# A change to a kernel

A Trainium2 kernel in raw Bass. Each change is traced through the code before it is run; then its result is given, and at the end why.

## The inputs

From the reference program:

~~~python
kernel_name = 'mk_sandwich_d2_jaxref_r4_b388b6'
~~~

The reference program's inputs, by name, type and shape:

~~~text
L0_attn_x: float32 [1, 4096, 256]
L0_attn_Wq: float32 [256, 256]
L0_attn_Wk: float32 [256, 256]
L0_attn_Wv: float32 [256, 256]
L0_attn_Wo: float32 [256, 256]
L0_attn_bo: float32 [256]
L0_ffn_W1: float32 [1024, 256]
L0_ffn_b1: float32 [1024]
L0_ffn_W2: float32 [256, 1024]
L0_ffn_b2: float32 [256]
L0_ffn_scale: float32 []
L1_attn_norm_w: float32 [2, 256]
L1_attn_in_proj_w: float32 [2, 1024, 256]
L1_attn_conv_w: float32 [2, 512, 4]
L1_attn_conv_b: float32 [2, 512]
L1_attn_x_proj_w: float32 [2, 48, 512]
L1_attn_dt_w: float32 [2, 512, 16]
L1_attn_dt_b: float32 [2, 512]
L1_attn_A_log: float32 [2, 512, 16]
L1_attn_Dp: float32 [2, 512]
L1_attn_out_w: float32 [2, 256, 512]
L1_ffn_W1: float32 [8, 256, 1024]
L1_ffn_b1: float32 [8, 1024]
L1_ffn_W2: float32 [8, 1024, 256]
L1_ffn_b2: float32 [8, 256]
L1_ffn_Wg: float32 [256, 8]
L1_ffn_bg: float32 [8]
~~~

## The kernel

This version passes the check below. Parts that the changes do not touch are left out, as marked.

~~~python
from contextlib import ExitStack
import concourse.bass as bass
from concourse import mybir
F32 = mybir.dt.float32
I32 = mybir.dt.int32
ALU = mybir.AluOpType
ACT = mybir.ActivationFunctionType
AX = mybir.AxisListType
P = 128
N = 4096
D = 256
KD = D // P
CH = 512
TPC = CH // P
NCH = N // CH
NT = N // P
# ... lines 17 to 20 left out
HID = 1024
# ... lines 22 to 26 left out
RANK = 16
TAPS = 4
SUB = 64
NSUB = CH // SUB
# ... lines 31 to 33 left out
NE = 8
SPARE = 2
class Net:
    def __init__(self, nc, ctx, dram, out):
        self.nc, self.ctx, self.dram, self.out = nc, ctx, dram, out
        self.x_all = self.sb(ctx, "x_res", [P, SPARE + NT, D])
# ... lines 40 to 43 left out
        self.carrier = ctx.enter_context(nc.semaphore("carrier"))
        self.own_pool = ctx.enter_context(nc.semaphore("own_pool"))
    def sb(self, ctx, name, shape, dt=F32):
        return ctx.enter_context(self.nc.sbuf_tensor(name, shape, dt))
    def banks(self, ctx, name):
        return [ctx.enter_context(self.nc.psum_tensor(f"{name}{i}", [P, 512], F32)) for i in range(8)]
    def own(self, name):
        self.sems.append(self.phase_ctx.enter_context(self.nc.semaphore(name)))
        return self.sems[-1]
    def sem(self, name):
        self.counts.append(self.own(name))
        return self.counts[-1]
    def start(self):
        with self.nc.Block() as block:
            @block.sync
            def _(sp):
                for count in self.counts:
                    sp.sem_inc(count, 1)
    def run(self, phase):
        with ExitStack() as self.phase_ctx:
            self.sems, self.counts = [], []
            phase(self)
            with self.nc.Block() as block:
                @block.sync
                def _(sp):
                    for used in self.sems:
                        sp.sem_clear(used)
# ... lines 71 to 79 left out
        last = nc.vector.bn_stats(st[:, j, :], t)
# ... lines 81 to 83 left out
        last = nc.vector.bn_aggr(mv[:, j, :], st[:, j, :])
    return last
def attention_phase(net):
    nc, dram, x = net.nc, net.dram, net.x
    with ExitStack() as ctx:
# ... lines 89 to 94 left out
        mv = net.sb(ctx, "a_mv", [P, TPC, 2])
        rstd = net.sb(ctx, "a_rstd", [P, TPC])
        xn = net.sb(ctx, "a_xn", [P, TPC, D])
# ... lines 98 to 106 left out
        update = net.sb(ctx, "a_update", [P, HEADS, VE])
        den = net.sb(ctx, "a_den", [P, HEADS])
        rden = net.sb(ctx, "a_rden", [P, HEADS])
        att = net.sb(ctx, "a_att", [P, D])
        attT = net.sb(ctx, "a_attT", [P, KD, P])
        z = net.sb(ctx, "a_z", [P, TPC, D])
        zn = net.sb(ctx, "a_zn", [P, TPC, D])
# ... lines 114 to 120 stand in the diff
        xT_psum, xT_done = net.sem("a_xT_psum"), net.sem("a_xT_done")
        qk_psum, qk_exp, phi_done = net.sem("a_qk_psum"), net.sem("a_qk_exp"), net.sem("a_phi_done")
        qh_dve, qh_act, qh_pool = net.sem("a_qh_dve"), net.sem("a_qh_act"), net.sem("a_qh_pool")
        update_done = net.sem("a_update_done")
        kv_psum, v_done, kt_exp, kt_done = (net.sem("a_kv_psum"), net.sem("a_v_done"),
                                            net.sem("a_kt_exp"), net.sem("a_kt_done"))
        s_psum, probs_done = net.sem("a_s_psum"), net.sem("a_probs_done")
        o_psum, u_psum, state_done = net.sem("a_o_psum"), net.sem("a_u_psum"), net.sem("a_state_done")
        att_done, attT_psum, attT_done = net.sem("a_att_done"), net.sem("a_attT_psum"), net.sem("a_attT_done")
        z_psum, z_stats, z_rstd = net.sem("a_z_psum"), net.sem("a_z_stats"), net.sem("a_z_rstd")
        net.start()
        with nc.Block() as block:
            @block.sync
            def _(sp):
                sp.dma_start(wqkv[:], dram["wqkv"]).then_inc(loaded, 16)
                sp.dma_start(wo[:], dram["wo"]).then_inc(loaded, 16)
# ... lines 137 to 147 stand in the diff
                pool.wait_ge(loaded, LOADS)
                def head(i):
                    pool.wait_ge(x_stats, 1 + i + 1)
                    inverse_root(net, pool, rstd[:], mv[:, :, 1]).then_inc(x_rstd, 1)
                def chunk(i, last_chunk):
                    pool.wait_ge(phi_done, 1 + i * 4 + 2)
                    pool.sem_inc(net.carrier, 1)
                    for h in range(ACT_HEADS, HEADS):
                        last = nc.gpsimd.tensor_scalar(qh[:, h, :], phi[:, 1, :],
                                                       head_rows[:, h % 8:h % 8 + 1], None, ALU.mult)
                    last.then_inc(qh_pool, 1)
                    if not last_chunk:
                        head(i + 1)
                    pool.wait_ge(z_stats, 1 + i + 1)
                    inverse_root(net, pool, rstd[:], mv[:, :, 1]).then_inc(z_rstd, 1)
# ... lines 163 to 167 left out
            def _(dve):
# ... lines 169 to 171 left out
                def head(i, own):
                    tiles = [x[:, i * TPC + j, :] for j in range(TPC)]
# ... lines 174 to 179 left out
                def chunk(i, last_chunk):
# ... lines 181 to 251 left out
            def _(act):
# ... lines 253 to 256 left out
                def chunk(i, last_chunk):
# ... lines 258 to 305 left out
            def _(pe):
# ... lines 307 to 314 left out
                def chunk(i, last_chunk):
# ... lines 316 to 382 left out
def ffn_phase(net):
    nc, dram, x = net.nc, net.dram, net.x
    RANK1 = 4
    with ExitStack() as ctx:
# ... lines 387 to 393 left out
        mv = net.sb(ctx, "f_mv", [P, TPC, 2])
        rstd = net.sb(ctx, "f_rstd", [P, TPC])
        xn = net.sb(ctx, "f_xn", [P, TPC, D])
# ... lines 397 to 400 left out
        B = net.banks(ctx, "f_bank")
        loaded, tok_done = net.own("f_loaded"), net.own("f_tok_done")
        own_dve = net.own("f_own_dve")
# ... lines 404 to 406 left out
        x_stats, x_rstd, xn_done = net.sem("f_x_stats"), net.sem("f_x_rstd"), net.sem("f_xn_done")
        xT_psum, xT_done = net.sem("f_xT_psum"), net.sem("f_xT_done")
# ... lines 409 to 413 left out
        with nc.Block() as block:
            @block.sync
            def _(sp):
                sp.dma_start(w1[:], dram["f_w1"]).then_inc(loaded, 16)
                sp.dma_start(w2[:], dram["f_w2"]).then_inc(loaded, 16)
                sp.dma_start(b1[:], dram["f_b1"]).then_inc(loaded, 16)
                sp.dma_start(b2[:], dram["f_b2"].partition_broadcast(P)).then_inc(loaded, 16)
                sp.dma_start(scale[:], dram["f_scale"].partition_broadcast(P)).then_inc(loaded, 16)
                sp.wait_ge(first_done, 1 + 1)
                for r in range(4 * RANK1):
                    sp.dma_start(tok[:, r, :], xn[1 + r:2 + r, 0, :]).then_inc(tok_done, 16)
            @block.gpsimd
            def _(pool):
                pool.wait_ge(first_stats, 1 + 1)
                inverse_root(net, pool, rstd[:, 0:1], mv[:, 0:1, 1]).then_inc(first_rstd, 1)
                def head(i):
                    pool.wait_ge(x_stats, 1 + i + 1)
                    inverse_root(net, pool, rstd[:], mv[:, :, 1]).then_inc(x_rstd, 1)
                def tail(i):
                    pool.wait_ge(z_stats, 1 + i + 1)
                    inverse_root(net, pool, rstd[:], mv[:, :, 1]).then_inc(z_rstd, 1)
                head(0)
                with pool.Fori(0, NCH - 1) as i:
                    head(i + 1)
                    tail(i)
                tail(NCH - 1)
            @block.vector
            def _(dve):
# ... lines 442 to 458 left out
                def head(i):
                    dve.sem_clear(own_dve)
                    tiles = [x[:, i * TPC + j, :] for j in range(TPC)]
# ... lines 462 to 491 left out
            def _(act):
                act.wait_ge(loaded, LOADS)
                def head(i):
                    act.wait_ge(xT_psum, 1 + i * TPC + TPC)
                    for k in range(KD):
                        nc.scalar.copy(xT[:, k, :], B[k][:]).then_inc(xT_done, 1)
                def hidden(i):
                    for m in range(KH):
                        act.wait_ge(h_psum, 1 + i * KH + m + 1)
                        if m == 0:
                            act.wait_ge(z_psum, 1 + i * TPC)
                        nc.scalar.activation(h[:, m, :], B[2 + m % 4][:], ACT.Gelu, bias=b1[:, m:m + 1]
                                             ).then_inc(h_done, 1)
                head(0)
                with act.Fori(0, NCH - 1) as i:
                    hidden(i)
                    head(i + 1)
                hidden(NCH - 1)
            @block.tensor
            def _(pe):
# ... lines 512 to 518 left out
                for m in range(KH):
                    r, half = m // 2, m % 2
                    for i in range(RANK1):
                        col = (m % 2) * D + i * (D // 4)
# ... lines 523 to 559 left out
TM = CM // P
assert TM == SPARE
NCM = N // CM
NSUB = CM // SUB
BETA = 0.6
RING, LEAD, OFF, NG = 4, 2, 10, 2
def mamba_phase(net, layer, xm):
    nc = net.nc
    dram = net.dram
    nm = lambda t: f"m{layer}_{t}"
    with ExitStack() as ctx:
        sb = lambda t, shape, dt=F32: net.sb(ctx, nm(t), shape, dt)
# ... lines 572 to 576 left out
        rstd, ssq, mean = sb("rstd", [P, TM]), sb("ssq", [P, TM]), sb("mean", [P, TM])
# ... lines 578 to 583 left out
        xp, low = small[0:RANK + 2 * NS, :], small[2 * NS:2 * NS + RANK + 1, :]
# ... lines 585 to 603 left out
        c_rows = nc.dram_tensor(nm("c_rows"), (2, NS, CM), F32, kind="Internal").ap()
# ... lines 605 to 618 left out
        with nc.Block() as block:
            @block.sync
            def _(sp):
# ... lines 622 to 634 left out
                def spread(c, par, g):
                    group = c * (NS // NG) + g
                    sp.wait_ge(s["hc_done"], 1 + AHEAD + (group - 1) * NG)
                    slot = g % 2
                    rows = c_rows[par, g * NG:(g + 1) * NG].rearrange("n t -> (n t)")
                    sp.dma_start(Cb[:, slot].rearrange("p n t -> p (n t)"), rows.partition_broadcast(P)
                                 ).then_inc(s[f"c_spread{slot}"], 16)
                def keep(q, par):
                    sp.wait_ge(s["xp_done"], 1 + q + 1)
                    sp.dma_start(c_rows[par], small[NS:2 * NS, :]).then_inc(s["c_kept"], 16)
                    sp.wait_ge(s["c_kept"], 1 + 16 * (q + 1))
                def place_rows(par, to, of, odd):
                    rows = slice(odd * SUB, (odd + 1) * SUB)
# ... lines 648 to 658 left out
                def place_u(q, par):
                    sp.wait_ge(s["ulo_done"], 1 + q * TM + TM)
                    for odd in range(2):
                        rows = slice(odd * SUB, (odd + 1) * SUB)
# ... lines 663 to 808 left out
            def _(dve):
# ... lines 810 to 828 left out
                def after(ins):
                    own[0] += 1
                    ins.then_inc(s["own_dve"], 1)
                    dve.wait_ge(s["own_dve"], own[0])
                def restart():
                    dve.sem_clear(s["own_dve"])
# ... lines 835 to 919 left out
            def _(act):
# ... lines 921 to 931 left out
                def head(q, par, at):
                    tiles = [xm[:, (q + 1) * TM + j, :] for j in range(TM)]
# ... lines 934 to 1207 left out
    net.parked = nc.dram_tensor("parked", (N, D), F32, kind="Internal").ap().rearrange("(n p) d -> p n d", p=P)
# ... lines 1209 to 1211 left out
def normalise_all(net, ctx, tag, parked, back):
    nc, x = net.nc, net.x
    st, mv = net.sb(ctx, tag + "st", [P, NT, 6]), net.sb(ctx, tag + "mv", [P, NT, 2])
    var, rstd, half = net.sb(ctx, tag + "var", [P, NT]), net.sb(ctx, tag + "rstd", [P, NT]), net.sb(ctx, tag + "half", [P, NT])
    tmp = net.sb(ctx, tag + "tmp", [P, 2, TPC, D])
    residual = net.sb(ctx, tag + "residual", [P, NT, D]) if back else None
    stats, root, own, done = net.sem(tag + "stats"), net.sem(tag + "root"), net.own(tag + "own"), net.sem(tag + "done")
    moved = net.own(tag + "moved")
    net.start()
    with nc.Block() as block:
        @block.sync
        def _(sp):
            if back:
                sp.dma_start(residual[:], parked).then_inc(moved, 16)
            else:
                sp.dma_start(parked, x).then_inc(moved, 16)
            sp.wait_ge(moved, 16)
        @block.gpsimd
        def _(pool):
            nc.gpsimd.memset(half[:], -0.5).then_inc(root, 1)
            if not back:
                nc.gpsimd.memset(net.x_all[:, 0:SPARE, :], 0.0)
            pool.wait_ge(root, 1 + 1)
            pool.wait_ge(stats, 1 + 1)
            nc.gpsimd.tensor_scalar(var[:], mv[:, :, 1], EPS, None, ALU.add).then_inc(root, 1)
            pool.wait_ge(root, 1 + 2)
            nc.gpsimd.tensor_tensor(rstd[:], var[:], half[:], ALU.pow).then_inc(root, 1)
            if back:
                pool.wait_ge(moved, 16)
                for i in range(NCH):
                    pool.wait_ge(done, 1 + i + 1)
                    tiles = slice(i * TPC, (i + 1) * TPC)
                    nc.gpsimd.tensor_tensor(x[:, tiles, :], residual[:, tiles, :], tmp[:, i % 2], ALU.add
                                            ).then_inc(root, 1)
        @block.vector
        def _(dve):
            layer_norm_stats(nc, dve, [x[:, j, :] for j in range(NT)], st, mv, own, 0).then_inc(stats, 1)
            dve.wait_ge(root, 1 + 3)
            dve.wait_ge(moved, 16)
            for i in range(NT):
                if back and i % TPC == 0 and i >= 2 * TPC:
                    dve.wait_ge(root, 1 + 3 + i // TPC - 1)
                to = tmp[:, i // TPC % 2, i % TPC, :] if back else x[:, i, :]
                last = nc.vector.tensor_scalar(to, x[:, i, :], mv[:, i, 0:1], rstd[:, i:i + 1],
                                               ALU.subtract, ALU.mult)
                if i % TPC == TPC - 1:
                    last.then_inc(done, 1)
def stream_in(net, parked):
    with ExitStack() as ctx:
        normalise_all(net, ctx, "si_", parked, False)
SLOT = 2 * P
NSLOT = NT + NE
# ... lines 1264 to 1307 stand in the diff
        wg, bg = sb("wg", [P, KD, NE]), sb("bg", [P, NE])
        residual, xn = sb("residual", [P, 2, TPC, D]), sb("xn", [P, 2, TPC, D])
        st, mv, shift = sb("st", [P, TPC, 6]), sb("mv", [P, 2, TPC, 2]), sb("shift", [P, 2, TPC])
        rstd = sb("rstd", [P, 2, TPC])
# ... lines 1312 to 1322 stand in the diff
        net.start()
        with nc.Block() as block:
            @block.sync
            def _(sp):
                sp.dma_start(wg[:], dram["e_wg"]).then_inc(s["loaded"], 16)
                sp.dma_start(bg[:], dram["e_bg"].partition_broadcast(P)).then_inc(s["loaded"], 16)
                for c in range(NCH):
                    if c >= 2:
                        sp.wait_ge(s["sum_done"], 1 + c - 1)
                    sp.dma_start(residual[:, c % 2], chunk(net.parked, c)).then_inc(s[f"back{c % 2}"], 16)
                    load(sp, c)
            @block.gpsimd
            def _(pool):
                def root(c):
# ... lines 1337 to 1341 left out
                    inverse_root(net, pool, rstd[:, c % 2], mv[:, c % 2, :, 1]).then_inc(s["root"], 1)
                def add(c):
                    pool.wait_ge(s["normal"], 1 + c + 1)
                    pool.wait_ge(s[f"back{c % 2}"], 16 * (c // 2 + 1))
                    nc.gpsimd.tensor_tensor(chunk(x, c), chunk(x, c), residual[:, c % 2], ALU.add).then_inc(s["sum_done"], 1)
                def root2(c):
                    pool.wait_ge(s["stats2"], 1 + c + 1)
                    pool.wait_ge(s["root"], 1 + min(c + 2, NCH))
                    pool.wait_ge(s["root2"], 1 + c)
# ... lines 1351 to 1361 stand in the diff
                def first(c):
                    if c >= 1:
                        dve.wait_ge(s["stats"], 1 + c)
# ... lines 1365 to 1373 left out
                def shifts(c):
                    dve.wait_ge(s["root"], 1 + c + 1)
                    nc.vector.scalar_tensor_tensor(shift[:, c % 2, :], mv[:, c % 2, :, 0], -1.0, rstd[:, c % 2, :],
                                                   ALU.mult, ALU.mult).then_inc(s["shift_done"], 1)
                def second(c):
# ... lines 1379 to 1384 left out
                    for j in range(TPC):
                        last = nc.vector.bn_aggr(mv2[:, c * TPC + j, :], st2[:, j, :])
                    last.then_inc(s["stats2"], 1)
                def rows(c):
# ... lines 1389 to 1394 stand in the diff
                def logits(c):
                    dve.wait_ge(s["g_psum"], 1 + c + 1)
                    nc.vector.tensor_tensor(chunk(gate, c), B[2 + c % 2][:, 0:TPC * NE].rearrange("p (j e) -> p j e", e=NE),
                                            bg[:].unsqueeze(1).broadcast_to([P, TPC, NE]), ALU.add).then_inc(s["g_done"], 1)
                first(0)
                first(1)
                shifts(0)
                for c in range(NCH):
                    if c + 1 < NCH:
                        shifts(c + 1)
# ... lines 1405 to 1411 stand in the diff
                logits(NCH - 1)
            @block.scalar
            def _(act):
# ... lines 1415 to 1420 left out
                def turned(c):
                    act.wait_ge(s["xT_psum"], 1 + c + 1)
                    act.wait_ge(s["g_psum"], 1 + c)
                    for k in range(KD):
                        nc.scalar.copy(xT[:, k, :], B[k][:]).then_inc(s["xT_done"], 1)
# ... lines 1426 to 1434 left out
            def _(pe):
                pe.wait_ge(s["loaded"], 32)
                for c in range(NCH):
                    pe.wait_ge(s["xT_done"], 1 + c * KD)
                    for j, t in enumerate(tiles_of(c)):
                        pe.wait_ge(s["xn_done"], 1 + t + 1)
# ... lines 1441 to 1443 left out
                    last.then_inc(s["xT_psum"], 1)
                    pe.wait_ge(s["xT_done"], 1 + (c + 1) * KD)
                    if c >= 2:
                        pe.wait_ge(s["g_done"], 1 + c - 1)
                    for j in range(TPC):
                        for k in range(KD):
# ... lines 1450 to 1459 stand in the diff
        top1, top2, col = (sb(t, [P, NT]) for t in ("top1", "top2", "col"))
        chosen, total, upto_tile, keep_on, where = (sb(t, [P, NE, NT]) for t in (
            "chosen", "total", "upto_tile", "keep_on", "where"))
# ... lines 1463 to 1470 stand in the diff
        net.start()
# ... lines 1472 to 1480 stand in the diff
                nc.gpsimd.memset(one_e[:], 1.0)
# ... lines 1482 to 1490 stand in the diff
                    own[0] += 1
                    ins.then_inc(s["own_dve"], 1)
                    dve.wait_ge(s["own_dve"], own[0])
                V = nc.vector
                after(V.tensor_reduce(top1[:], gate[:], AX.X, ALU.max))
                V.tensor_tensor(gate[:], gate[:], over(top1), ALU.subtract).then_inc(s["exp_in"], 1)
                dve.wait_ge(s["exp_out"], 1 + 1)
# ... lines 1498 to 1509 left out
                V.tensor_tensor(turned(chosen), one1[:], one2[:], ALU.add).then_inc(s["chosen_done"], 1)
                V.tensor_tensor(top2[:], top2[:], top1[:], ALU.subtract).then_inc(s["pair_in"], 1)
                dve.wait_ge(s["pair_out"], 1 + 1)
# ... lines 1513 to 1516 left out
                dve.wait_ge(s["count_psum"], 1 + 1)
# ... lines 1518 to 1522 left out
                after(V.tensor_tensor_scan(ends[:], one_e[:], tiles[:], 0.0, ALU.mult, ALU.add))
                after(V.tensor_tensor(tiles[:], ends[:], tiles[:], ALU.subtract))
                after(V.tensor_scalar(tiles[:], tiles[:], float(SLOT), -1.0, ALU.mult, ALU.add))
                after(V.tensor_tensor(flat(where), flat(upto_tile), flat(total), ALU.subtract))
                after(V.tensor_tensor(flat(where), flat(where), B[0][:, 0:NE * NT], ALU.add))
# ... lines 1528 to 1594 stand in the diff
    with ExitStack() as ctx:
        sb = lambda t, shape, dt=F32: net.sb(ctx, "x_" + t, shape, dt)
        b1, b2 = sb("b1", [P, NE * KH]), sb("b2", [P, NE, D])
        x_in = sb("x_in", [P, 2, T2, D])
        xhi, xlo = sb("xhi", [P, 2, KD, SLOT], BF16), sb("xlo", [P, 2, KD, SLOT], BF16)
        h = sb("h", [P, 2, 2, SLOT])
        hhi, hlo = sb("hhi", [P, 2, KH, SLOT], BF16), sb("hlo", [P, 2, KH, SLOT], BF16)
# ... lines 1602 to 1609 stand in the diff
        flat = lambda t: t.rearrange("p a b -> p (a b)")
        def rounds(engine, body):
            body(0, True, False)
            with engine.Fori(1, PAIRS - 1) as i:
                body(i, False, False)
            body(PAIRS - 1, False, True)
        def expert(engine, k):
            return engine.value_load(tile_expert[0:1, bass.ts(k, 1)], min_val=0, max_val=NE - 1)
        net.start()
        with nc.Block() as block:
            @block.sync
# ... lines 1621 to 1651 stand in the diff
                    for k in range(KD):
                        for t in range(T2):
                            last = nc.tensor.transpose(XB[par][:, (k * T2 + t) * P:(k * T2 + t + 1) * P],
                                                       x_in[:, par, t, k * P:(k + 1) * P], net.ident[:])
                    last.then_inc(s[f"xT_psum{par}"], 1)
                def layer1(i, par, e, first):
                    pe.wait_ge(s[f"xlo_done{par}"], 1 + i + 1)
                    for g in range(GROUPS):
# ... lines 1660 to 1663 left out
                        pe.sem_inc(net.carrier, 1)
# ... lines 1665 to 1684 left out
                def body(i, first, last_round):
                    e = [expert(pe, i * 2 + par) for par in range(2)]
                    for par in range(2):
                        layer1(i, par, e[par], first)
                        if not last_round:
                            turn(i + 1, par, False)
                    for par in range(2):
                        layer2(i, par, e[par], first)
# ... lines 1693 to 1696 left out
            def _(act):
                act.wait_ge(s["loaded"], 32)
                def part(i, par):
# ... lines 1700 to 1703 left out
                def body(i, first, last_round):
# ... lines 1705 to 1725 left out
            def _(dve):
                dve.wait_ge(s["loaded"], 32)
                def part(i, par):
# ... lines 1729 to 1732 left out
                def body(i, first, last_round):
                    e = [expert(dve, i * 2 + par) for par in range(2)]
                    for par in range(2):
                        for g in range(GROUPS):
                            rows = (slice(None), par, slice(2 * g, 2 * g + 2))
# ... lines 1738 to 1740 left out
                            dve.sem_inc(net.carrier, 1)
                            nc.vector.tensor_copy(hhi[rows], h[:, g % 2]).then_inc(s[f"hhi_done{par}"], 1)
                            dve.wait_ge(s[f"hhi_done{par}"], 1 + i * GROUPS + g + 1)
                            dve.sem_inc(net.carrier, 1)
                            nc.vector.tensor_tensor(hlo[rows], h[:, g % 2], hhi[rows], ALU.subtract
                                                    ).then_inc(s[f"hlo_done{par}"], 1)
                        if not last_round:
                            part(i + 1, par)
# ... lines 1749 to 1755 stand in the diff
                                                ).then_inc(s[f"y_done{par}"], 1)
# ... lines 1757 to 1765 stand in the diff
        st, mv, rstd = net.sb(ctx, "q_st", [P, TPC, 6]), net.sb(ctx, "q_mv", [P, 2, TPC, 2]), net.sb(ctx, "q_rstd", [P, 2, TPC])
        z_first, z_sum, z_parts, z_stats, z_rstd, z_norm, x_done = (net.sem("q_" + t) for t in (
            "z_first", "z_sum", "z_parts", "z_stats", "z_rstd", "z_norm", "x_done"))
# ... lines 1769 to 1778 stand in the diff
                    sp.dma_start(out_rows[:, tiles, :], x[:, tiles, :]).then_inc(stored, 16)
# ... lines 1780 to 1806 stand in the diff
                        last = nc.vector.tensor_scalar(z[:, par, j, :], got[:, c * TPC + j, 0, :],
                                                       share[:, c * TPC + j, 0:1], None, ALU.mult)
                    last.then_inc(z_first, 1)
# ... lines 1810 to 1823 left out
                def result(c):
# ... lines 1825 to 1831 left out
                    tiles = x[:, c * TPC:(c + 1) * TPC, :]
                    nc.vector.tensor_tensor(tiles, tiles, z[:, par], ALU.add).then_inc(x_done, 1)
# ... lines 1834 to 1836 left out
                    result(c - 1)
                result(NCH - 1)
def build(nc, dram, out, phases):
# ... lines 1840 to 1846 stand in the diff
                nc.gpsimd.memset(net.half[:], -0.5)
                nc.gpsimd.memset(net.x_all[:, 0:SPARE, :], 0.0)
            @block.sync
            def _(sp):
                sp.dma_start(net.x, dram["x"].rearrange("(n p) d -> p n d", p=P)).then_inc(stored, 16)
                sp.dma_start(net.ident[:], dram["ident"]).then_inc(stored, 16)
                sp.wait_ge(stored, 32)
# ... lines 1854 to 1858 left out
def layout(a):
    import numpy as np
    def rows(w):
        return np.ascontiguousarray(w.reshape(-1, P, w.shape[-1]).transpose(1, 0, 2))
    def col(v):
# ... lines 1864 to 1905 left out
    d |= {
        "e_w1": np.ascontiguousarray(a["L1_ffn_W1"].reshape(NE, KD, P, HID).transpose(0, 2, 1, 3)),
        "e_b1": np.ascontiguousarray(a["L1_ffn_b1"].reshape(NE, KH, P).transpose(2, 0, 1)),
        "e_w2": np.ascontiguousarray(a["L1_ffn_W2"].reshape(NE, KH, P, D).transpose(0, 2, 1, 3)),
        "e_b2": a["L1_ffn_b2"],
        "e_wg": rows(a["L1_ffn_Wg"]),
        "e_bg": a["L1_ffn_bg"],
# ... lines 1913 to 1918 stand in the diff
def kernel(**inputs):
    from concourse import bacc
    from concourse.bass_utils import run_bass_kernel_spmd
    arrays = layout(inputs)
    nc = bacc.Bacc("TRN2", target_bir_lowering=False, num_devices=1)
    dram = {name: nc.dram_tensor(f"in_{name}", a.shape, mybir.dt.from_np(a.dtype), kind="ExternalInput").ap()
# ... lines 1925 to 1929 left out
~~~

## The check

Each version is built for the chip and then run in the instruction-level simulator with its race detector on. The run must end, and the outputs must be finite and agree with the reference within bounds. A version can fail by a data race, a semaphore race, a deadlock, NaN or inf, wrong values, a read of memory that it has not written, or a refusal by the build. The simulator fills memory that was never written with NaN and refuses most reads of bytes that still belong to an earlier tile.

## Change 1, to the kernel above

~~~diff
--- before.py
+++ after.py
@@ -114,7 +114,7 @@
         B = net.banks(ctx, "a_bank")
         HG = HEADS // 4
         DVE_HEADS, ACT_HEADS = 9, 13
-        loaded, zeroed = net.own("a_loaded"), net.own("a_zeroed")
+        loaded = net.own("a_loaded")
         ones_set = net.sem("a_ones_set")
         own_dve, own_act = net.own("a_own_dve"), net.own("a_own_act")
         x_stats, x_rstd, xn_done = net.sem("a_x_stats"), net.sem("a_x_rstd"), net.sem("a_xn_done")
@@ -137,11 +137,6 @@
                 sp.dma_start(bo[:], dram["bo"].partition_broadcast(P)).then_inc(loaded, 16)
                 sp.dma_start(causal[:], dram["causal"]).then_inc(loaded, 16)
                 sp.dma_start(head_rows[:], dram["head_rows"]).then_inc(loaded, 16)
-                sp.wait_ge(loaded, 5 * 16)
-                filled = net.slots_x.rearrange("(i p r) d -> i p r d", p=P, r=SPARE)
-                for i in range(NSLOT * SLOT // (P * SPARE)):
-                    sp.dma_start(filled[i], net.x_all[:, 0:SPARE, :]).then_inc(zeroed, 16)
-                sp.wait_ge(zeroed, NSLOT * SLOT // (P * SPARE) * 16)
             LOADS = 5 * 16
             @block.gpsimd
             def _(pool):
@@ -1264,44 +1259,47 @@
 WB = (KD * HID + KH * D) // P
 IDX = mybir.dt.int32
 EARLY = NE
-def expert_weights(net, ctx, tag, whi, wlo, pieces):
+ROUND = 12582912.0
+def expert_weights(net, ctx, tag, whi, wlo, pieces, split):
     dram = net.dram
-    W1 = KD * HID
-    stage = net.sb(ctx, tag + "stage", [P, 2, W1])
-    loaded = [net.own(f"{tag}weights{par}") for par in range(2)]
+    W1 = KD * HID // split
+    RINGW = 2 * split
+    stage = net.sb(ctx, tag + "stage", [P, RINGW, W1])
+    loaded = [net.own(f"{tag}weights{at}") for at in range(RINGW)]
     hi_done, lo_done = net.sem(tag + "hi_done"), net.sem(tag + "lo_done")
-    cols = lambda i: slice(pieces[i] * W1, (pieces[i] + 1) * W1)
+    cols = lambda i: slice((pieces[0] * split + i) * W1, (pieces[0] * split + i + 1) * W1)
     def load(sp, i):
-        if i >= 2:
-            sp.wait_ge(lo_done, 1 + i - 1)
-        of = dram[("e_w1", "e_w2")[pieces[i] % 2]][pieces[i] // 2]
-        sp.dma_start(stage[:, i % 2, :], of.rearrange("p a b -> p (a b)")).then_inc(loaded[i % 2], 16)
+        if i >= RINGW:
+            sp.wait_ge(lo_done, 1 + i - RINGW + 1)
+        piece, part = pieces[i // split], i % split
+        of = dram[("e_w1", "e_w2")[piece % 2]][piece // 2].rearrange("p a b -> p (a b)")
+        sp.dma_start(stage[:, i % RINGW, :], of[:, part * W1:(part + 1) * W1]).then_inc(loaded[i % RINGW], 16)
     def high(act, i):
-        act.wait_ge(loaded[i % 2], (i // 2 + 1) * 16)
-        net.nc.scalar.copy(whi[:, cols(i)], stage[:, i % 2, :]).then_inc(hi_done, 1)
-    def low(dve, i):
-        dve.wait_ge(hi_done, 1 + i + 1)
-        net.nc.vector.tensor_tensor(wlo[:, cols(i)], stage[:, i % 2, :], whi[:, cols(i)], ALU.subtract).then_inc(lo_done, 1)
+        act.wait_ge(loaded[i % RINGW], (i // RINGW + 1) * 16)
+        net.nc.scalar.copy(whi[:, cols(i)], stage[:, i % RINGW, :]).then_inc(hi_done, 1)
+    def low(engine, ops, i):
+        engine.wait_ge(hi_done, 1 + i + 1)
+        ops.tensor_tensor(wlo[:, cols(i)], stage[:, i % RINGW, :], whi[:, cols(i)], ALU.subtract).then_inc(lo_done, 1)
     return load, high, low
 def moe_phases(net):
     nc = net.nc
-    slots_x = net.slots_x
-    slots_y = nc.dram_tensor("slots_y", (NSLOT * SLOT, D), F32, kind="Internal").ap()
+    xn_rows = nc.dram_tensor("xn_rows", (N, D), F32, kind="Internal").ap()
+    y_rows = nc.dram_tensor("y_rows", (2 * N + 1, D), F32, kind="Internal").ap()
     with ExitStack() as ctx:
         keep = lambda s, shape, dt=F32: net.sb(ctx, "r_" + s, shape, dt)
         mv, rstd = keep("mv", [P, NT, 2]), keep("rstd", [P, NT])
         gate, share = keep("gate", [P, NT, NE]), keep("share", [P, NT, 2])
-        slot = keep("slot", [P, NT, 2], IDX)
+        from_row = keep("from_row", [P, 2 * NSLOT], IDX)
+        to_row = keep("to_row", [P, 2 * NSLOT], IDX)
         tile_expert = keep("tile_expert", [P, NSLOT], IDX)
         with ExitStack() as weights:
             whi = net.sb(weights, "r_whi", [P, NE * WB * P], BF16)
             wlo = net.sb(weights, "r_wlo", [P, NE * WB * P], BF16)
-            net.run(lambda n: moe_gate(n, mv, rstd, gate, whi, wlo))
-            net.run(lambda n: moe_route(n, gate, share, slot, tile_expert))
-            net.run(lambda n: moe_scatter(n, mv, rstd, slot, slots_x, whi, wlo))
-            net.run(lambda n: moe_experts(n, tile_expert, whi, wlo, slots_x, slots_y))
-        net.run(lambda n: moe_combine(n, share, slot, slots_y))
-def moe_gate(net, mv2, rstd2, gate, whi, wlo):
+            net.run(lambda n: moe_gate(n, mv, rstd, gate, xn_rows, whi, wlo))
+            net.run(lambda n: moe_route(n, gate, share, from_row, to_row, tile_expert, whi, wlo))
+            net.run(lambda n: moe_experts(n, tile_expert, whi, wlo, from_row, to_row, xn_rows, y_rows))
+        net.run(lambda n: moe_combine(n, share, y_rows))
+def moe_gate(net, mv2, rstd2, gate, xn_rows, whi, wlo):
     nc, dram, x = net.nc, net.dram, net.x
     with ExitStack() as ctx:
         sb = lambda s, shape, dt=F32: net.sb(ctx, "g_" + s, shape, dt)
@@ -1312,11 +1310,12 @@
         st2 = sb("st2", [P, TPC, 6])
         xT = sb("xT", [P, KD, CH])
         B = net.banks(ctx, "g_bank")
-        s = {n: net.own("g_" + n) for n in ("loaded", "back0", "back1")}
+        s = {n: net.own("g_" + n) for n in ("loaded", "back0", "back1", "kept0", "kept1")}
         s.update({n: net.sem("g_" + n) for n in (
             "parts stats root shift_done normal sum_done parts2 stats2 root2 xn_done "
             "xT_psum xT_done g_psum g_done").split()})
-        load, high, low = expert_weights(net, ctx, "g_", whi, wlo, range(EARLY))
+        load, high, low = expert_weights(net, ctx, "g_", whi, wlo, range(EARLY), 1)
+        rows_of = xn_rows.rearrange("(n p) d -> p n d", p=P)
         tiles_of = lambda c: range(c * TPC, (c + 1) * TPC)
         chunk = lambda t, c: t[:, c * TPC:(c + 1) * TPC, :]
         chunk2 = lambda t, c: t[:, c * TPC:(c + 1) * TPC]
@@ -1351,11 +1350,19 @@
                     inverse_root(net, pool, chunk2(rstd2, c), chunk(mv2, c)[:, :, 1]).then_inc(s["root2"], 1)
                 root(0)
                 root(1)
+                def keep(c):
+                    pool.wait_ge(s["xn_done"], 1 + (c + 1) * TPC)
+                    nc.gpsimd.dma_start(chunk(rows_of, c), xn[:, c % 2]).then_inc(s[f"kept{c % 2}"], 16)
                 for c in range(NCH):
                     add(c)
                     root2(c)
                     if c + 2 < NCH:
                         root(c + 2)
+                    if c >= 1:
+                        keep(c - 1)
+                keep(NCH - 1)
+                for par in range(2):
+                    pool.wait_ge(s[f"kept{par}"], NCH // 2 * 16)
             @block.vector
             def _(dve):
                 dve.wait_ge(s["loaded"], 32)
@@ -1389,6 +1396,7 @@
                     dve.wait_ge(s["root2"], 1 + c + 1)
                     if c >= 2:
                         dve.wait_ge(s["xT_psum"], 1 + c - 1)
+                        dve.wait_ge(s[f"kept{c % 2}"], c // 2 * 16)
                     for j, t in enumerate(tiles_of(c)):
                         nc.vector.tensor_scalar(xn[:, c % 2, j, :], x[:, t, :], mv2[:, t, 0:1], rstd2[:, t:t + 1],
                                                 ALU.subtract, ALU.mult).then_inc(s["xn_done"], 1)
@@ -1405,7 +1413,7 @@
                     second(c)
                     if c + 2 < NCH:
                         first(c + 2)
-                    low(dve, c)
+                    low(dve, nc.vector, c)
                     rows(c)
                     if c >= 1:
                         logits(c - 1)
@@ -1450,10 +1458,15 @@
                             last = nc.tensor.matmul(B[2 + c % 2][:, j * NE:(j + 1) * NE], xT[:, k, j * P:(j + 1) * P],
                                                     wg[:, k, :], start=(k == 0), stop=(k == KD - 1))
                     last.then_inc(s["g_psum"], 1)
-def moe_route(net, gate, share, slot, tile_expert):
+def moe_route(net, gate, share, from_row, to_row, tile_expert, whi, wlo):
     nc, dram = net.nc, net.dram
+    GROUP, PAIRS, ROWS = 4, 2 * NT, 2 * NSLOT
     with ExitStack() as ctx:
         sb = lambda s, shape, dt=F32: net.sb(ctx, "o_" + s, shape, dt)
+        lane, code = sb("lane", [P, P]), sb("code", [P, NT, 2])
+        sent_to, group_no, lane_no = (sb(t, [P, NT, 2]) for t in ("sent_to", "group_no", "lane_no"))
+        in_lane, in_group = sb("in_lane", [P, 2, GROUP, P]), sb("in_group", [P, 2, GROUP, ROWS])
+        table, less1, less2 = (sb(t, [P, ROWS]) for t in ("table", "less1", "less2"))
         rank, bound, tile_no = sb("rank", [P, NE]), sb("bound", [P, NT]), sb("tile_no", [P, NSLOT])
         upto, ones = sb("upto", [P, P]), sb("ones", [P, P])
         one1, one2, tmp = (sb(t, [P, NT, NE]) for t in ("one1", "one2", "tmp"))
@@ -1463,8 +1476,10 @@
         tiles, ends, one_e = sb("tiles", [P, NE]), sb("ends", [P, NE]), sb("one_e", [P, NE])
         passed, number = sb("passed", [P, NSLOT, NE]), sb("number", [P, NSLOT])
         B = net.banks(ctx, "o_bank")
-        names = "loaded own_dve setup exp_in exp_out pair_in pair_out chosen_done count_psum".split()
+        names = "loaded own_dve setup exp_in exp_out pair_in pair_out chosen_done count_psum one_hot placed".split()
         s = {n: (net.own if n in ("loaded", "own_dve") else net.sem)("o_" + n) for n in names}
+        load, high, low = expert_weights(net, ctx, "o_", whi, wlo, range(EARLY, 2 * NE), 2)
+        UNITS = 2 * (2 * NE - EARLY)
         over = lambda t: t[:].unsqueeze(2).broadcast_to([P, NT, NE])
         flat = lambda t: t[:].rearrange("p e i -> p (e i)")
         turned = lambda t: t[:].rearrange("p e i -> p i e")
@@ -1472,9 +1487,12 @@
         with nc.Block() as block:
             @block.sync
             def _(sp):
-                for t, key in ((rank, "rank"), (bound, "bound"), (tile_no, "tile_no")):
+                for t, key in ((rank, "rank"), (bound, "bound"), (tile_no, "tile_no"), (lane, "lane")):
                     sp.dma_start(t[:], dram[key].partition_broadcast(P)).then_inc(s["loaded"], 16)
                 sp.dma_start(upto[:], dram["causal"]).then_inc(s["loaded"], 16)
+                sp.dma_start(code[:], dram["code"]).then_inc(s["loaded"], 16)
+                for i in range(UNITS):
+                    load(sp, i)
             @block.gpsimd
             def _(pool):
                 nc.gpsimd.memset(ones[:], 1.0)
@@ -1482,9 +1500,11 @@
                 nc.gpsimd.memset(keep_on[:], 1.0).then_inc(s["setup"], 1)
                 pool.wait_ge(s["setup"], 1 + 1)
                 nc.gpsimd.memset(keep_on[:, :, 0:1], 0.0).then_inc(s["setup"], 1)
+                for i in range(UNITS):
+                    low(pool, nc.gpsimd, i)
             @block.vector
             def _(dve):
-                dve.wait_ge(s["loaded"], 64)
+                dve.wait_ge(s["loaded"], 96)
                 dve.wait_ge(s["setup"], 1 + 2)
                 own = [0]
                 def after(ins):
@@ -1528,67 +1548,60 @@
                 after(V.tensor_tensor(where[:], where[:], tiles[:].unsqueeze(2).broadcast_to([P, NE, NT]), ALU.add))
                 for i, one in enumerate((one1, one2)):
                     after(V.tensor_tensor(tmp[:], one[:], turned(where), ALU.mult))
-                    after(V.tensor_reduce(col[:], tmp[:], AX.X, ALU.add))
-                    after(V.tensor_copy(slot[:, :, i], col[:]))
+                    after(V.tensor_reduce(sent_to[:, :, i], tmp[:], AX.X, ALU.add))
+                after(V.tensor_scalar(group_no[:], sent_to[:], -(P - 1) / 2.0, 1.0 / P, ALU.add, ALU.mult))
+                after(V.tensor_scalar(group_no[:], group_no[:], ROUND, None, ALU.add))
+                after(V.tensor_scalar(group_no[:], group_no[:], ROUND, None, ALU.subtract))
+                after(V.scalar_tensor_tensor(lane_no[:], group_no[:], -float(P), sent_to[:], ALU.mult, ALU.add))
+                pairs = lambda t: t[:].rearrange("p n i -> p (n i)")
+                for q in range(PAIRS // GROUP):
+                    if q >= 2:
+                        dve.wait_ge(s["placed"], 1 + q - 1)
+                    of = slice(q * GROUP, (q + 1) * GROUP)
+                    for a in range(GROUP):
+                        at = q * GROUP + a
+                        V.tensor_scalar(in_lane[:, q % 2, a, :], lane[:], pairs(lane_no)[:, at:at + 1],
+                                        pairs(code)[:, at:at + 1], ALU.is_equal, ALU.mult)
+                    V.tensor_tensor(in_group[:, q % 2], lane[:, 0:ROWS].unsqueeze(1).broadcast_to([P, GROUP, ROWS]),
+                                    pairs(group_no)[:, of].unsqueeze(2).broadcast_to([P, GROUP, ROWS]), ALU.is_equal
+                                    ).then_inc(s["one_hot"], 1)
                 after(V.tensor_tensor(passed[:], ends[:].unsqueeze(1).broadcast_to([P, NSLOT, NE]),
                                       tile_no[:].unsqueeze(2).broadcast_to([P, NSLOT, NE]), ALU.is_le))
                 after(V.tensor_reduce(number[:], passed[:], AX.X, ALU.add))
                 after(V.tensor_scalar(number[:], number[:], float(NE - 1), None, ALU.min))
                 after(V.tensor_copy(tile_expert[:], number[:]))
+                dve.wait_ge(s["placed"], 1 + PAIRS // GROUP)
+                after(V.tensor_scalar(table[:], B[2][:, 0:ROWS], float(2 * N), None, ALU.add))
+                V.tensor_scalar(less1[:], table[:], float(N), -float(N), ALU.is_ge, ALU.mult)
+                after(V.tensor_scalar(less2[:], table[:], float(2 * N), -float(N), ALU.is_ge, ALU.mult))
+                V.tensor_copy(to_row[:], table[:])
+                after(V.tensor_tensor(less1[:], less1[:], less2[:], ALU.add))
+                after(V.tensor_tensor(table[:], table[:], less1[:], ALU.add))
+                after(V.tensor_copy(from_row[:], table[:]))
             @block.scalar
             def _(act):
                 act.wait_ge(s["exp_in"], 1 + 1)
                 nc.scalar.activation(gate[:], gate[:], ACT.Exp).then_inc(s["exp_out"], 1)
+                high(act, 0)
                 act.wait_ge(s["pair_in"], 1 + 1)
                 nc.scalar.activation(top2[:], top2[:], ACT.Exp).then_inc(s["pair_out"], 1)
+                for i in range(1, UNITS):
+                    high(act, i)
             @block.tensor
             def _(pe):
-                pe.wait_ge(s["loaded"], 64)
+                pe.wait_ge(s["loaded"], 96)
                 pe.wait_ge(s["setup"], 1 + 2)
                 pe.wait_ge(s["chosen_done"], 1 + 1)
                 nc.tensor.matmul(B[0][:, 0:NE * NT], upto[:], flat(chosen), start=True, stop=True)
                 nc.tensor.matmul(B[1][:, 0:NE * NT], ones[:], flat(chosen), start=True, stop=True
                                  ).then_inc(s["count_psum"], 1)
-def moe_scatter(net, mv, rstd, slot, slots_x, whi, wlo):
-    nc, x = net.nc, net.x
-    HELD = 12
-    with ExitStack() as ctx:
-        xn = net.sb(ctx, "c_xn", [P, HELD, D])
-        ready = net.sem("c_ready")
-        sent = [net.own(f"c_sent{at}") for at in range(HELD)]
-        load, high, low = expert_weights(net, ctx, "c_", whi, wlo, range(EARLY, 2 * NE))
-        PIECES = 2 * NE - EARLY
-        net.start()
-        with nc.Block() as block:
-            @block.gpsimd
-            def _(pool):
-                for t in range(NT):
-                    pool.wait_ge(ready, 1 + t + 1)
-                    for i in range(2):
-                        nc.gpsimd.indirect_dma_start(slots_x, bass.IndirectOffsetOnAxis(slot[:, t, i:i + 1], 0),
-                                                     xn[:, t % HELD, :], None).then_inc(sent[t % HELD], 16)
-                for at in range(HELD):
-                    pool.wait_ge(sent[at], (NT - at + HELD - 1) // HELD * 32)
-            @block.sync
-            def _(sp):
-                for i in range(PIECES):
-                    load(sp, i)
-            @block.scalar
-            def _(act):
-                for i in range(PIECES):
-                    high(act, i)
-            @block.vector
-            def _(dve):
-                for t in range(NT):
-                    if t >= HELD:
-                        dve.wait_ge(sent[t % HELD], t // HELD * 32)
-                    nc.vector.tensor_scalar(xn[:, t % HELD, :], x[:, t, :], mv[:, t, 0:1], rstd[:, t:t + 1],
-                                            ALU.subtract, ALU.mult).then_inc(ready, 1)
-                    if t >= HELD and t % 2 == 0 and (t - HELD) // 2 < PIECES:
-                        low(dve, (t - HELD) // 2)
-                for i in range((NT - HELD) // 2, PIECES):
-                    low(dve, i)
-def moe_experts(net, tile_expert, whi, wlo, slots_x, slots_y):
+                for q in range(PAIRS // GROUP):
+                    pe.wait_ge(s["one_hot"], 1 + q + 1)
+                    for a in range(GROUP):
+                        last = nc.tensor.matmul(B[2][:, 0:ROWS], in_lane[:, q % 2, a, :], in_group[:, q % 2, a, :],
+                                                start=(q == 0 and a == 0), stop=(q == PAIRS // GROUP - 1 and a == GROUP - 1))
+                    last.then_inc(s["placed"], 1)
+def moe_experts(net, tile_expert, whi, wlo, from_row, to_row, xn_rows, y_rows):
     nc, dram = net.nc, net.dram
     PAIRS, T2 = NSLOT // 2, SLOT // P
     GROUPS = KH // 2
@@ -1602,8 +1615,6 @@
         y = sb("y", [P, 2, T2, D])
         banks = net.banks(ctx, "x_bank")
         HB, XB, YB = banks[0:4], banks[4:6], banks[6:8]
-        in_rows = slots_x.rearrange("(k p t) d -> k p t d", p=P, t=T2)
-        out_rows = slots_y.rearrange("(k p t) d -> k p t d", p=P, t=T2)
         s = {n: net.own("x_" + n) for n in ("loaded", "x_in0", "x_in1", "y_out0", "y_out1")}
         s.update({n + str(par): net.sem(f"x_{n}{par}") for par in range(2) for n in (
             "xT_psum", "xhi_done", "xlo_done", "h_psum", "h_done", "hhi_done", "hlo_done", "y_psum", "y_done")})
@@ -1621,31 +1632,37 @@
             def _(sp):
                 sp.dma_start(b1[:], dram["e_b1"].rearrange("p e m -> p (e m)")).then_inc(s["loaded"], 16)
                 sp.dma_start(b2[:], dram["e_b2"].partition_broadcast(P)).then_inc(s["loaded"], 16)
+            @block.gpsimd
+            def _(pool):
                 def fetch(i, par):
-                    sp.dma_start(x_in[:, par], in_rows[i * 2 + par]).then_inc(s[f"x_in{par}"], 16)
-                def body(i, first, last):
-                    if not last:
-                        for par in range(2):
-                            sp.wait_ge(s[f"xT_psum{par}"], 1 + i + 1)
-                            fetch(i + 1, par)
+                    for t in range(T2):
+                        at = (i * 2 + par) * T2 + t
+                        nc.gpsimd.indirect_dma_start(x_in[:, par, t, :], None, xn_rows,
+                                                     bass.IndirectOffsetOnAxis(from_row[:, at:at + 1], 0)
+                                                     ).then_inc(s[f"x_in{par}"], 16)
+                def send(i, par):
+                    pool.wait_ge(s[f"y_done{par}"], 1 + i + 1)
+                    for t in range(T2):
+                        at = (i * 2 + par) * T2 + t
+                        nc.gpsimd.indirect_dma_start(y_rows, bass.IndirectOffsetOnAxis(to_row[:, at:at + 1], 0),
+                                                     y[:, par, t, :], None).then_inc(s[f"y_out{par}"], 16)
                 for par in range(2):
                     fetch(0, par)
-                rounds(sp, body)
-            @block.gpsimd
-            def _(pool):
-                with pool.Fori(0, PAIRS) as i:
+                for i in range(PAIRS):
+                    if i + 1 < PAIRS:
+                        for par in range(2):
+                            pool.wait_ge(s[f"xT_psum{par}"], 1 + i + 1)
+                            fetch(i + 1, par)
                     for par in range(2):
-                        pool.wait_ge(s[f"y_done{par}"], 1 + i + 1)
-                        pool.sem_inc(net.carrier, 1)
-                        nc.gpsimd.dma_start(out_rows[i * 2 + par], y[:, par]).then_inc(s[f"y_out{par}"], 16)
+                        send(i, par)
                 for par in range(2):
-                    pool.wait_ge(s[f"y_out{par}"], PAIRS * 16)
+                    pool.wait_ge(s[f"y_out{par}"], PAIRS * T2 * 16)
             @block.tensor
             def _(pe):
                 PARTS_X = ((wlo, xhi), (whi, xlo), (whi, xhi))
                 PARTS_H = ((hlo, whi), (hhi, wlo), (hhi, whi))
                 def turn(i, par, first):
-                    pe.wait_ge(s[f"x_in{par}"], i * 16 + 16)
+                    pe.wait_ge(s[f"x_in{par}"], i * (T2 * 16) + T2 * 16)
                     if not first:
                         pe.wait_ge(s[f"xlo_done{par}"], 1 + i)
                     pe.sem_inc(net.carrier, 1)
@@ -1749,7 +1766,7 @@
                     for par in range(2):
                         dve.wait_ge(s[f"y_psum{par}"], 1 + i + 1)
                         if not first:
-                            dve.wait_ge(s[f"y_out{par}"], i * 16)
+                            dve.wait_ge(s[f"y_out{par}"], i * (T2 * 16))
                         dve.sem_inc(net.carrier, 1)
                         nc.vector.tensor_tensor(y[:, par], YB[par][:].rearrange("p (t d) -> p t d", d=D),
                                                 b2[:, bass.ts(e[par], 1), :].broadcast_to([P, T2, D]), ALU.add
@@ -1757,9 +1774,8 @@
                 for par in range(2):
                     part(0, par)
                 rounds(dve, body)
-def moe_combine(net, share, slot, slots_y):
+def moe_combine(net, share, y_rows):
     nc, x = net.nc, net.x
-    LEAD_Q = 3
     with ExitStack() as ctx:
         got = net.sb(ctx, "q_got", [P, NT, 2, D])
         z = net.sb(ctx, "q_z", [P, 2, TPC, D])
@@ -1769,10 +1785,15 @@
         rows = [net.own(f"q_rows{c}") for c in range(NCH)]
         stored = net.own("q_stored")
         out_rows = net.out.rearrange("(n p) d -> p n d", p=P)
+        of_choice = y_rows[0:2 * N, :].rearrange("(i n p) d -> p i n d", i=2, p=P)
         net.start()
         with nc.Block() as block:
             @block.sync
             def _(sp):
+                for c in range(NCH):
+                    tiles = slice(c * TPC, (c + 1) * TPC)
+                    for i in range(2):
+                        sp.dma_start(got[:, tiles, i, :], of_choice[:, i, tiles, :]).then_inc(rows[c], 16)
                 for c in range(NCH):
                     sp.wait_ge(x_done, 1 + c + 1)
                     tiles = slice(c * TPC, (c + 1) * TPC)
@@ -1780,27 +1801,17 @@
                 sp.wait_ge(stored, NCH * 16)
             @block.gpsimd
             def _(pool):
-                def gather(c):
-                    for t in range(c * TPC, (c + 1) * TPC):
-                        for i in range(2):
-                            nc.gpsimd.indirect_dma_start(
-                                got[:, t, i, :], None, slots_y,
-                                bass.IndirectOffsetOnAxis(slot[:, t, i:i + 1], 0)).then_inc(rows[c], 16)
                 def root(c):
                     pool.wait_ge(z_stats, 1 + c + 1)
                     pool.wait_ge(z_rstd, 1 + c)
                     inverse_root(net, pool, rstd[:, c % 2], mv[:, c % 2, :, 1]).then_inc(z_rstd, 1)
-                for c in range(LEAD_Q):
-                    gather(c)
                 for c in range(NCH):
-                    if c + LEAD_Q < NCH:
-                        gather(c + LEAD_Q)
                     root(c)
             @block.vector
             def _(dve):
                 def sums(c):
                     par = c % 2
-                    dve.wait_ge(rows[c], TPC * 2 * 16)
+                    dve.wait_ge(rows[c], 2 * 16)
                     if c >= 2:
                         dve.wait_ge(x_done, 1 + c - 1)
                     for j in range(TPC):
@@ -1840,7 +1851,6 @@
     with ExitStack() as ctx:
         net = Net(nc, ctx, dram, out)
         stored = ctx.enter_context(nc.semaphore("stored"))
-        net.slots_x = nc.dram_tensor("slots_x", (NSLOT * SLOT, D), F32, kind="Internal").ap()
         with nc.Block() as block:
             @block.gpsimd
             def _(pool):
@@ -1913,6 +1923,8 @@
         "rank": np.arange(NE, 0, -1).astype(np.float32),
         "bound": (np.arange(NT) * 2 * P).astype(np.float32),
         "tile_no": np.arange(NT + NE).astype(np.float32),
+        "lane": t.astype(np.float32),
+        "code": (np.arange(2)[None, None, :] * N + np.arange(NT)[None, :, None] * P + t[:, None, None] - 2 * N).astype(np.float32),
     }
     return {k: np.ascontiguousarray(v) for k, v in d.items()}
 PHASES = (attention_phase, ffn_phase, mamba_phases, moe_phases)
~~~

### Trace

1. Hunks in order.
- Attention: `zeroed` and the SP zero fill of `slots_x` go.
- `expert_weights`: a `split`, a ring of `2*split` stages, `low` takes an engine.
- `moe_phases`: DRAM `xn_rows` (4096 rows) and `y_rows` (8193 rows); `from_row`, `to_row` [128, 80] int32 replace `slot`.
- `moe_gate`: Pool `keep(c)` DMAs of `xn`, sems `kept0/1`, a DVE wait.
- `moe_route`: new tiles, bank `B[2]`, sems `one_hot`, `placed`, weight units on SP, ACT and Pool, `loaded` 96.
- `moe_scatter` goes.
- `moe_experts`: indirect gathers and scatters on Pool, counts times T2.
- `moe_combine`: plain loads on SP.
- `build` drops `slots_x`; `layout` adds `lane`, `code`.

2. Attention. Does any wait go with the removed block? Only `zeroed` waits, all removed together. The five DMAs still raise `loaded` to 80 = LOADS, and `pool.wait_ge(loaded, LOADS)` stands. Every use of `slots_x` in the printed lines is removed too.

3. Weight ring. For split 1: RINGW 2, W1 2048, the same arithmetic as before. For split 2: W1 1024, RINGW 4, UNITS 16. `load(4)` waits `lo_done` 2, so low(0) is complete. `load(15)` waits 13, low(11) complete, slot 3. `high(15)` waits `loaded[3]` 64, its fourth load; only one load per slot is in flight. `cols(0)` = 16384..17408, `cols(15)` ends at 32768, the size of `whi`. Piece 8+i//2, part i%2, matches the column order. low(i) waits `hi_done` 2+i, which also covers the read of stage by ACT. Pool operands are SBUF only, elementwise subtract on Pool; the skill page on GPSIMD allows it and forbids PSUM.

4. Can the route engines block each other? SP issues six small DMAs before the units. Pool performs `setup` memsets before low(0). ACT waits `exp_in`, then high(0), which needs only SP, then `pair_in`. DVE needs no weight unit. No cycle exists.

5. Gate. `keep(0)` waits `xn_done` 5, `keep(7)` waits 33. DVE rows(2) waits `kept0` 16, rows(7) waits `kept1` 48: keeps 1, 3, 5. Is keep(c-2) reachable? Pool issues it in trip c-1, after root(c+1), which wants stats of c+1; DVE does first(c+1) in its trip c-1 before rows(c-1). keep(c-2) wants rows(c-2), earlier still. shifts(c+1) needs root(c+1), which Pool issues before keep(c-2). No cycle. The closing waits at 64 on each parity cover all eight stores before the phase ends, so `xn_rows` is wholly in DRAM.

6. Slot numbers. `tiles` holds start*256 - 1 and `upto` counts inclusively, so `sent_to` runs from 0 to at most 10239. With s = 128g + l, (s-63.5)/128 = g + (l-63.5)/128, within 0.497 of g; adding and subtracting 12582912 in two written fp32 steps rounds to g. s=127 gives 0.496, so 0; s=128 gives 0.504, so 1. `lane_no` = s - 128g. Each step is inside `after`, so reads follow a completed write.

7. One-hot loop: PAIRS 64, GROUP 4, 16 trips. q=0,1 take free halves. q=2 waits `placed` 2, which PE reaches after q=0. q=15 waits 15, after q=13. The four `in_lane` writes carry no increment; the `in_group` write behind them does. Does its completion cover them? The skill page calls the VectorE queue strict FIFO, so the last completion implies the others. PE waits 2+q and signals on its last matmul, and matmuls complete in order. Two pointer scalars, both fp32: legal. `code` arrives under `loaded` 96 = six DMAs.

8. Bank `B[2]`: output [128, 80] fp32 = 320 bytes. start only at q=0, a=0; no other matmul touches that bank. Each (lane, group) gets at most one nonzero product, code -8192..-1, times 1; exact. DVE reads after `placed` 17. The bank was wholly written in these columns, with zero for padding slots.

9. Decode. table = value + 8192 gives i*4096 + token, or 8192 for padding. less1 is -4096 from 4096 up, less2 -4096 from 8192 up: `from_row` = token, padding 0. `to_row` = i*4096 + token, padding 8192, the last of 8193 rows. less1 lacks an increment; `after` on less2 follows it in order. The read of table by `to_row` precedes the awaited add before table is rewritten. int32 copies of exact integers are right. All indices are in bounds.

10. Expert rounds. Column at = (2i+par)*2+t, lane p is slot k*256+t*128+p, the same in gather and scatter, and tile k still belongs to one expert. PE turn(0) waits 32; turn(i) waits 32i+32. Fetch(i+1) is held by `xT_psum` 2+i, so two gathers per parity are in flight and the full count is waited. DVE in round 1 waits `y_out` 32, round 19 waits 608; the end waits 640 = 20*2*16. Pool does fetch(i+1) before send(i), and turn(i) does not depend on send(i), so there is no cycle.

11. Could scatters collide? Real rows are distinct. About 2048 padding slots all name row 8192, within one DMA and across unordered DMAs of both parities. The skill page on DMA says a repeated index keeps one writer's data, and that DMAs on one queue are not ordered. So strictly this row has unordered writes. Combine reads `y_rows[0:2 * N, :]`, which excludes it, so no value depends on them. Whether the detector resolves indirect rows and flags them is not shown: the passing scatter had many scatters in flight into one tensor, but with unique rows. This remains open as the main risk.

12. Space. Experts phase: x 34816, weights 131072, r_ 2464, ident 512 (assumed, unseen), and b1 256, b2 8192, x_in 4096, xhi+xlo 4096, h 4096, hhi+hlo 16384, y 4096 = 41216. Total 210080 against about 212,800; growth is 384 bytes. Small hidden Net tiles have about 2,700 bytes. Route: 165888 + 2464 + 512 + about 36992 = 205856, below that.

13. Combine. `of_choice` [p, i, n, d] reads row i*4096+n*128+p, as written. Two loads of [128, 4, 256] give 32 on `rows[c]`, matching `2 * 16`. All 8192 rows were written once and the final `y_out` waits order them. `got` is fresh and each part has one writer.

14. Weighing: indices, counts and rings all close. The only fault candidate is the shared dump row, possible as a race report, harmless to values. The riskiest access otherwise is the indirect gather into `x_in`, closed by `pool.wait_ge(s[f"xT_psum{par}"], 1 + i + 1)` and the PE wait on `T2 * 16`. The forecast is a pass, with a data race as the alternative.

Verdict before the run: it passes the check (chance of passing: 73 in 100).

### Result

The version failed with a data race.

~~~text
RaceCondition: Single-core race (core 0)
WRITE(y_rows) without proper synchronization with prior op WRITE(y_rows) that updates x_y_out1 to 112, but this WRITE only waited on x_y_out1 >= 96 since its last clear or decrement (1041 increments before that are not counted). Both are SDMA packets (numbered per (queue, engine) ring, over the whole run, in the order their producers registered them): prior is packets on SWDGE queue 0 (qPoolDynamic) engines 0,1,2,3,4,5,6,7,8,9,10,11,12,13,14,15 (#42 on engine 0); current is packets on SWDGE queue 0 (qPoolDynamic) engines 0,1,2,3,4,5,6,7,8,9,10,11,12,13,14,15 (#43 on engine 0): the two DMAs spr [cut]
Prior Instruction I-22407 :  PL DMACopy out=[dt.float32@y_rows_set:[[256, 8193], [1, 256]]] in=[dt.float32@x_y_set+512:[[1024, 128], [1, 256]], dt.int32@r_to_row_set+14:[[80, 128], [1, 1]], R[Pool_last_index_22405]] queue=qPoolDynamic mode=Copy oob_is_err=True cce_op=AluOpType.bypass single_packet=False ant_dge_precooked=False  update:S[x_y_out1]+=16
Current Instruction I-22410 :  PL DMACopy out=[dt.float32@y_rows_set:[[256, 8193], [1, 256]]] in=[dt.float32@x_y_set+768:[[1024, 128], [1, 256]], dt.int32@r_to_row_set+15:[[80, 128], [1, 1]], R[Pool_last_index_22408]] queue=qPoolDynamic mode=Copy oob_is_err=True cce_op=AluOpType.bypass single_packet=False ant_dge_precooked=False  update:S[x_y_out1]+=16
~~~

## Trying a fix

Step 11 found it: `to_row` columns 14 and 15 are the two halves of `send(3, 1)`. The current scatter's `x_y_out1` >= 96 leaves out the prior one's rise to 112. The message is cut before any row. Distinct padding rows also end repeats within one DMA.

~~~diff
--- before.py
+++ after.py
@@ -1285,5 +1285,5 @@
     nc = net.nc
     xn_rows = nc.dram_tensor("xn_rows", (N, D), F32, kind="Internal").ap()
-    y_rows = nc.dram_tensor("y_rows", (2 * N + 1, D), F32, kind="Internal").ap()
+    y_rows = nc.dram_tensor("y_rows", (2 * N + NSLOT * SLOT, D), F32, kind="Internal").ap()
     with ExitStack() as ctx:
         keep = lambda s, shape, dt=F32: net.sb(ctx, "r_" + s, shape, dt)
@@ -1467,5 +1467,5 @@
         sent_to, group_no, lane_no = (sb(t, [P, NT, 2]) for t in ("sent_to", "group_no", "lane_no"))
         in_lane, in_group = sb("in_lane", [P, 2, GROUP, P]), sb("in_group", [P, 2, GROUP, ROWS])
-        table, less1, less2 = (sb(t, [P, ROWS]) for t in ("table", "less1", "less2"))
+        table, less1, less2, spare = (sb(t, [P, ROWS]) for t in ("table", "less1", "less2", "spare"))
         rank, bound, tile_no = sb("rank", [P, NE]), sb("bound", [P, NT]), sb("tile_no", [P, NSLOT])
         upto, ones = sb("upto", [P, P]), sb("ones", [P, P])
@@ -1492,4 +1492,5 @@
                 sp.dma_start(upto[:], dram["causal"]).then_inc(s["loaded"], 16)
                 sp.dma_start(code[:], dram["code"]).then_inc(s["loaded"], 16)
+                sp.dma_start(spare[:], dram["spare_row"]).then_inc(s["loaded"], 16)
                 for i in range(UNITS):
                     load(sp, i)
@@ -1505,5 +1506,5 @@
             @block.vector
             def _(dve):
-                dve.wait_ge(s["loaded"], 96)
+                dve.wait_ge(s["loaded"], 112)
                 dve.wait_ge(s["setup"], 1 + 2)
                 own = [0]
@@ -1575,5 +1576,7 @@
                 V.tensor_scalar(less1[:], table[:], float(N), -float(N), ALU.is_ge, ALU.mult)
                 after(V.tensor_scalar(less2[:], table[:], float(2 * N), -float(N), ALU.is_ge, ALU.mult))
-                V.tensor_copy(to_row[:], table[:])
+                after(V.scalar_tensor_tensor(spare[:], less2[:], -1.0 / N, spare[:], ALU.mult, ALU.mult))
+                after(V.tensor_tensor(spare[:], spare[:], table[:], ALU.add))
+                V.tensor_copy(to_row[:], spare[:])
                 after(V.tensor_tensor(less1[:], less1[:], less2[:], ALU.add))
                 after(V.tensor_tensor(table[:], table[:], less1[:], ALU.add))
@@ -1590,5 +1593,5 @@
             @block.tensor
             def _(pe):
-                pe.wait_ge(s["loaded"], 96)
+                pe.wait_ge(s["loaded"], 112)
                 pe.wait_ge(s["setup"], 1 + 2)
                 pe.wait_ge(s["chosen_done"], 1 + 1)
@@ -1926,4 +1929,5 @@
         "lane": t.astype(np.float32),
         "code": (np.arange(2)[None, None, :] * N + np.arange(NT)[None, :, None] * P + t[:, None, None] - 2 * N).astype(np.float32),
+        "spare_row": (np.arange(2 * (NT + NE))[None, :] * P + t[:, None]).astype(np.float32),
     }
     return {k: np.ascontiguousarray(v) for k, v in d.items()}
~~~

Padding slot n now goes to row 8192 + n, at most 18431 of 18432; real slots keep their rows, since `less2` is zero there. No two scatters share a row, and every product and sum is exact in fp32. `loaded` reaches 112 after seven DMAs. The new tile takes 320 bytes, about 206176 in the route phase. The remaining risk is a detector that treats indirect writes as the whole tensor, though earlier sends passed, or another fault hidden behind this one. Chance of passing: 85 in 100.

The patched version passed the check.

The pass confirms that one row per padding slot removes the reported write overlap; the patched version was not run on a chip. It cures the fault and adds no wait between scatters. It gives up memory: `y_rows` grows from 8193 to 18432 rows, and a seventh DMA and a 320-byte tile join the route phase. The printed code shows no other scatter to mend.

## Why change 1 failed

The rule is in the Trainium skill's page on DMA: one queue does not order two DMAs' writes, and only the completion semaphore does; indices must also be unique within one DMA. Before the change the scatter named unique slots, and the result rows left by plain DMAs, one separate tile each.

On a chip the old writes are just as unordered, but combine reads only `y_rows[0:2 * N, :]`. By the code, no output depends on row 8192, so only the checker objects. Not run on a chip.

The trace in hindsight. Step 11 found the place, "This remains open as the main risk", and then did not follow it. It leaned on values: "no value depends on them". The check lists a data race as a failure by itself, whether or not the bytes are read. Step 11 also noted that the older scatter had unique rows but drew from it only that the question was open; that uniqueness was the protection, and the change gave it up for padding. Step 2 missed one removed wait, `sp.wait_ge(loaded, 5 * 16)`, without harm: the diff leaves the other waits on `loaded` in that phase alone.

The printed sizes decided it, with whole tiles per expert inferred, since the lines that count the tiles are left out: 10240 slots less 8192 choices leave exactly 2048 padding slots, and eight experts can fill or part-fill at most 39 of the 40 tiles, so the two halves of tile 39 are always padding. In the failing version all got one row, and nothing waited on `y_out` between t=0 and t=1. Step 14 then ranked this below a pass although no line closed it. Step 10 counted the waits correctly but asked only about `x_in`, the reuse of `y` and cycles, never about two DRAM writes. The patched version keeps those waits and changes the rows.

To carry over. When scattered rows are redirected to a shared dump row, check that no two DMAs in flight can both name it. The race check does not excuse the overlap because nobody reads the row; between DMAs, unique spare rows or a completion wait cure it. No wait can go between repeats within one DMA; for those the skill's page on DMA asks for unique rows.
